# A change to a kernel

A Trainium2 kernel in raw Bass. Each change is traced through the code before it is run; then its result is given, and at the end why.

## The inputs

From the reference program:

~~~python
kernel_name = 'mk_conv_seq_d1_conv_nhwc512_0f6552'
_drawn_inputs = setup_inputs
def setup_inputs(seed: int = 0):
    np.random.seed(seed)
    _w = jnp.asarray
    def _rec_inputs():
        import jax
        import jax.numpy as jnp
        _gk = jax.random.key(seed)
        x = -0.0001748 + 1 * jax.random.normal(jax.random.fold_in(_gk, 1), (16, 30, 30, 512), jnp.float32)
        return x
    x = _rec_inputs()
    def _L0_conv_setup():
        import jax, jax.numpy as jnp
        import numpy as np
        D_MODEL = 512
        NUM_HEADS = 8
        BIAS_SIZE = 2 * 30 - 1
        LN_EPS = 1e-05
        def _spatial_bias_matrix(spatial_bias, H, W):
            idx = jnp.arange(H * W)
            hh, ww = (idx // W, idx % W)
            dist = jnp.abs(hh[:, None] - hh[None, :]) + jnp.abs(ww[:, None] - ww[None, :])
            return spatial_bias[:, 0][dist]
        key = jax.random.key(seed)
        ks = jax.random.split(key, 12)
        d = D_MODEL
        s = 1.0 / np.sqrt(d)
        inp = {'x': jax.random.normal(ks[0], (16, 30, 30, d), dtype=jnp.float32), 'wq': jax.random.normal(ks[1], (d, d), dtype=jnp.float32) * s, 'bq': jnp.zeros((d,), jnp.float32), 'wk': jax.random.normal(ks[2], (d, d), dtype=jnp.float32) * s, 'bk': jnp.zeros((d,), jnp.float32), 'wv': jax.random.normal(ks[3], (d, d), dtype=jnp.float32) * s, 'bv': jnp.zeros((d,), jnp.float32), 'wo': jax.random.normal(ks[4], (d, d), dtype=jnp.float32) * s, 'bo': jnp.zeros((d,), jnp.float32), 'ln_gamma': jnp.ones((d,), jnp.float32), 'ln_beta': jnp.zeros((d,), jnp.float32), 'spatial_bias': jax.random.normal(ks[5], (BIAS_SIZE, BIAS_SIZE), dtype=jnp.float32) * 0.02}
        return inp
    _L0_conv_all = _L0_conv_setup()
    _L0_conv_in = {k: v for k, v in _L0_conv_all.items() if k in ('wq', 'bq', 'wk', 'bk', 'wv', 'bv', 'wo', 'bo', 'ln_gamma', 'ln_beta', 'spatial_bias', )}
    del _L0_conv_all
    return {
        "x": x,
        "L0_conv_wq": _L0_conv_in["wq"],
        "L0_conv_bq": _L0_conv_in["bq"],
        "L0_conv_wk": _L0_conv_in["wk"],
        "L0_conv_bk": _L0_conv_in["bk"],
        "L0_conv_wv": _L0_conv_in["wv"],
        "L0_conv_bv": _L0_conv_in["bv"],
        "L0_conv_wo": _L0_conv_in["wo"],
        "L0_conv_bo": _L0_conv_in["bo"],
        "L0_conv_ln_gamma": _L0_conv_in["ln_gamma"],
        "L0_conv_ln_beta": _L0_conv_in["ln_beta"],
        "L0_conv_spatial_bias": _L0_conv_in["spatial_bias"],
    }
def setup_inputs(seed=0):
    import zlib
    import numpy as np
    out = dict(_drawn_inputs(seed))
    spreads = {'L0_conv_bq': (0.0, 0.8),
     'L0_conv_bk': (0.0, 2.0),
     'L0_conv_bv': (0.0, 0.1),
     'L0_conv_bo': (0.0, 0.1),
     'L0_conv_ln_gamma': (1.0, 0.2),
     'L0_conv_ln_beta': (0.0, 0.1)}
    factors = {'L0_conv_spatial_bias': 39.002}
    for name, (base, spread) in spreads.items():
        noise = np.random.default_rng([zlib.crc32(name.encode()), seed]).standard_normal(out[name].shape)
        drawn = base * np.exp(spread * noise) if base else spread * noise
        out[name] = jnp.asarray(drawn.astype(out[name].dtype))
    for name, factor in factors.items():
        out[name] = (out[name] * factor).astype(out[name].dtype)
    return out
~~~

## The kernel

This version passes the check below. Parts that the changes do not touch are left out, as marked.

~~~python
from contextlib import ExitStack
import concourse.bass as bass
from concourse import mybir
F32 = mybir.dt.float32
F32R = mybir.dt.float32r
ALU = mybir.AluOpType
ACT = mybir.ActivationFunctionType
B, GRID, D, HEADS = 16, 30, 512, 8
S = GRID * GRID
DK = D // HEADS
ROWS = 4
TT = ROWS * GRID
NT = -(-S // TT)
SP_ = NT * TT
LAST = S - (NT - 1) * TT
# ... lines 16 to 28 stand in the diff
TERMS = [(0, 0), (0, 1), (1, 0)]
QUERY, KEY = 0, 1
AHEAD = 3
EXP_AHEAD = 2
NORM_AHEAD = 1
BUFS = 4
PIECES = [(KEY, 0), (KEY, 1), (QUERY, 0), (QUERY, 1)]
# ... lines 36 to 45 left out
    return out
PLAN = [
    piece_steps(1, {6: 2, 7: 2, 8: 4, 10: 4, 11: 4}),
    piece_steps(2, {1: 2, 2: 1, 3: 1, 5: 2, 6: 1, 7: 1, 8: 2, 9: 2, 10: 2, 11: 2}),
    piece_steps(3, {1: 2, 2: 1, 3: 1, 5: 2, 6: 1, 7: 1, 8: 2, 9: 2, 10: 2, 11: 2}),
# ... lines 51 to 57 stand in the diff
    work = []
    p, v = divmod(u, PER_PAIR)
    if p == PAIRS - 1 and last and v > PER_GROUP and v % PER_GROUP in (1, 2):
        work += [("final", 2 * (v // PER_GROUP) - 2 + v % PER_GROUP - 1)]
    if p == 0:
        if v < NT // 2:
            work += [("value", 2 * v), ("value", 2 * v + 1)]
        if v % PER_GROUP == 1 and not first:
            work += [("out", v // 2), ("out", v // 2 + 1)]
    if not (p == PAIRS - 1 and last):
        work += PLAN[p].get(v, [])
    if u in XT_UNITS and not last:
        work += [("xt", XT_UNITS.index(u))]
    return work
PROLOGUE = [("first_xt", t) for t in range(NT)] + [("steps", 0, j, 0, KT) for j in range(len(PIECES))]
def bank_of(use):
    if use[0] == "xt":
        return 0
    if use[0] == "piece":
        return PIECE_BANKS[use[1]][use[2]]
    return use[1] % 2
def uses_of(works, bank=None):
# ... lines 80 to 85 left out
    return [w for w in uses if bank is None or bank_of(w) == bank]
def works_of(units, first=False, last=False):
    return [w for u in units for w in background(u, first, last)]
def his_of(uses):
    return sum(2 if w[0] == "piece" else 1 if w[0] in ("xt", "first_xt") else 0 for w in uses)
def counts(bank):
    lots = [uses_of(PROLOGUE, bank), uses_of(works_of(range(UNITS), first=True), bank),
# ... lines 93 to 95 left out
class Image:
    xt = "xt"
    def __init__(self, b, first=False, last=False):
        self.b, self.first, self.last = b, first, last
    def start(self, bank, what):
        before, in_first, in_middle = COUNTS[bank][what]
# ... lines 102 to 104 left out
    def use(self, use):
        bank = bank_of(use)
        return self.start(bank, 0) + self.uses(bank).index(use)
    def hi(self, use):
        bank = bank_of(use)
        uses = self.uses(bank)
        return self.start(bank, 1) + his_of(uses[:uses.index(use)])
    def uses_before_unit(self, u, bank):
        return self.start(bank, 0) + len(uses_of(works_of(range(u), self.first, self.last), bank))
    def unit(self, u):
        return self.b * UNITS + u
class Prologue:
    b, first, last = -1, True, False
    xt = "first_xt"
    def use(self, use):
        return uses_of(PROLOGUE, bank_of(use)).index(use)
    def hi(self, use):
        uses = uses_of(PROLOGUE, bank_of(use))
        return his_of(uses[:uses.index(use)])
def images(eng, body):
    body(Image(0, first=True))
    with eng.Fori(1, B - 1) as b:
        body(Image(b))
    body(Image(B - 1, last=True))
def attention_layernorm(nc, x, wq, bq, wk, bk, wv, bv, wo, bo, gamma, beta, spatial_bias, out):
    x_t = x.rearrange("b h w d -> b (h w) d")
    out_t = out.rearrange("b h w d -> b (h w) d")
    with ExitStack() as ctx:
        def sb(name, shape, dt=F32):
            return ctx.enter_context(nc.sbuf_tensor(name, shape, dt))
        def sem(name):
            return ctx.enter_context(nc.semaphore(name))
        def dram(name, shape, dt):
            return nc.dram_tensor(name, shape, dt, kind="Internal").ap()
        wqk_split = dram("wqk_split", [PAIRS, 128, 2, 2, KT, 128], F32)
        bias_grid = dram("bias_grid", [BIAS + 2, BIAS], F32)
        bias_by_w = dram("bias_by_w", [GRID, BIAS + 2, GRID], F32)
        wqk_sb = sb("wqk_sb", [128, 2, KT, 128], F32R)
        wv_sb = sb("wv_sb", [128, 2, KT, D], F32R)
        wo_sb = sb("wo_sb", [128, 2, KT, D], F32R)
        window = sb("window", [TT, WIN, GRID])
# ... lines 146 to 155 stand in the diff
        x_nat = y = tokens
        bv_all = sb("bv_all", [TT, D])
        bo_all = sb("bo_all", [TT, D])
        gamma_all = sb("gamma_all", [TT, D])
        beta_all = sb("beta_all", [TT, D])
# ... lines 161 to 177 stand in the diff
        wq_split = ctx_t[:, :, :, 0:D]
        s_ps = ctx.enter_context(nc.psum_tensor("s_ps", [128, 2, 2, 512], F32))
        t_ps = ctx.enter_context(nc.psum_tensor("t_ps", [128, 2, 512], F32))
        pv_ps = ctx.enter_context(nc.psum_tensor("pv_ps", [128, 512], F32))
        spare_ps = ctx.enter_context(nc.psum_tensor("spare_ps", [128, 512], F32))
# ... lines 183 to 196 left out
        window_in = sem("window_in")
        cleared = sem("cleared")
        ident_zero = sem("ident_zero")
        ident_ok = sem("ident_ok")
        scores_full = sem("scores_full")
        scores_min = sem("scores_min")
        exp_done = sem("exp_done")
        inv_done = sem("inv_done")
# ... lines 205 to 207 left out
        t0_moved = sem("t0_moved")
        t1_moved = sem("t1_moved")
        pv_full = sem("pv_full")
        ctx_hi = sem("ctx_hi")
        ctx_lo = sem("ctx_lo")
        bank_full = [sem("spare_full"), sem("side_full")]
        bank_hi = [sem("spare_hi"), sem("side_hi")]
        bank_free = [sem("spare_free"), sem("side_free")]
# ... lines 216 to 224 left out
        mean_done = sem("mean_done")
        eps_done = sem("eps_done")
# ... lines 227 to 232 left out
        def rows(t):
            return LAST if t == NT - 1 else TT
        banks = [spare_ps, pv_ps]
        def halves(ap):
            return ap.rearrange("p (a c) -> p a c", a=2)
# ... lines 238 to 244 stand in the diff
            cols = slice(PIECES[j][1] * HALF, PIECES[j][1] * HALF + HALF)
            for head in range(2):
                a, c = DK * head, DK * (1 - head)
                eng.dma_start(k_sb[c:c + DK, p % 2, head, :, cols].bitcast(F32),
                              k_sb[a:a + DK, p % 2, head, :, cols].bitcast(F32)).then_inc(k_copied, 16)
        def y_of(t, final):
            return last_tokens[0:rows(t), t, :] if final else y[0:rows(t), t % 2, :]
        @block.sync
        def _(sp):
            sp.dma_start(raw[0], wk.rearrange("(t p) n -> p t n", p=128)).then_inc(wk_raw, 16)
            sp.dma_start(line_raw[:, :], spatial_bias[:, 0:1].rearrange("a b -> b a"),
                         allow_slow_non_contiguous=True).then_inc(line_in, 16)
            for t in range(NT):
                sp.dma_start(first_x(t)[0:rows(t), :], x_t[0, t * TT:t * TT + rows(t), :]).then_inc(first_x_in[t], 16)
            sp.dma_start(raw[1], wq.rearrange("(t p) n -> p t n", p=128)).then_inc(wq_raw, 16)
            for dst, src in ((bk_col, bk), (bq_col, bq)):
                sp.dma_start(dst[:, :], src.rearrange("(t p) -> p t", p=128), allow_slow_non_contiguous=True
                             ).then_inc(columns_in, 16)
            sp.wait_ge(grid_made, 5)
            sp.dma_start(bias_grid, grid).then_inc(grid_kept, 16)
            for kind, src, kept, split in ((KEY, wk_split, wk_kept, 2), (QUERY, wq_split, wq_kept, 3)):
                sp.wait_ge(w_lo, split)
                for part in range(2):
                    for p in range(PAIRS):
                        sp.dma_start(wqk_split[p, :, kind, part, :, :],
                                     src[:, part, :, 128 * p:128 * p + 128].bitcast(F32)
                                     ).then_inc(kept, 16)
            for r, w in zip(raw, (wv, wo)):
                sp.dma_start(r, w.rearrange("(t p) n -> p t n", p=128)).then_inc(wvo_raw, 16)
            sp.wait_ge(grid_kept, 16)
            windows = bass.AP(tensor=bias_grid.tensor, offset=bias_grid.offset + GRID - 1,
                              ap=[[BIAS, BIAS + 2], [-1, GRID], [1, GRID]])
# ... lines 277 to 285 stand in the diff
            def load_x(b, t):
                sp.dma_start(x_nat[0:rows(t), t % 2, :], x_t[b, t * TT:t * TT + rows(t), :]).then_inc(x_in[t % 2], 16)
            def load_residual(b, t):
                sp.dma_start(y[0:rows(t), t % 2, :], x_t[b, t * TT:t * TT + rows(t), :]
                             ).then_inc(res_in[t % 2], 16)
# ... lines 291 to 293 left out
            def store(b, g):
                for t in (2 * g, 2 * g + 1):
                    sp.wait_ge(shifted, NT * b + t + 1)
                    sp.dma_start(out_t[b, t * TT:t * TT + rows(t), :], tokens[0:rows(t), t % 2, :]
                                 ).then_inc(stored[t % 2], 16)
                if g + 1 < NT // 2:
                    for i in range(2):
                        sp.wait_ge(stored[i], 16 * (NT // 2 * b + g + 1))
                        load_residual(b, 2 * g + 2 + i)
            def store_final(t):
                sp.wait_ge(shifted, NT * (B - 1) + t + 1)
                sp.dma_start(out_t[B - 1, t * TT:t * TT + rows(t), :], y_of(t, True)).then_inc(stored[t % 2], 16)
            def body(im):
                for u in range(UNITS):
                    if im.last and u == (PAIRS - 1) * PER_PAIR:
                        use = ("piece", PAIRS - 1, len(PIECES) - 1)
                        sp.wait_ge(bank_full[bank_of(use)], im.use(use) + 1)
                        for t in range(NT):
                            sp.dma_start(y_of(t, True), x_t[B - 1, t * TT:t * TT + rows(t), :]
                                         ).then_inc(res_in[t % 2], 16)
                    for work in background(u - 3, im.first, im.last) if u > 3 else []:
                        if work[0] == "final":
# ... lines 316 to 322 stand in the diff
                            copy_keys(sp, im, work[1], work[2])
                    if not im.last:
                        if u == XT_UNITS[0] - 8:
                            for t in range(2):
                                if im.first:
                                    sp.wait_ge(bank_full[t], COUNTS[t][0][0])
                                else:
                                    sp.wait_ge(stored[t], 16 * (NT // 2) * im.b)
                                    sp.nop(nofuse=True)
                                load_x(im.b + 1, t)
                        t = u - XT_UNITS[0] - 1
                        if 0 <= t < NT - 2:
                            sp.wait_ge(bank_full[0], im.use(("xt", t)) + 1)
                            load_x(im.b + 1, t + 2)
                        if t == NT - 1:
                            sp.wait_ge(bank_full[0], im.use(("xt", t)) + 1)
                            sp.nop(nofuse=True)
            images(sp, body)
            for u in range(UNITS - 3, UNITS + 1):
                for work in background(u, False, True):
                    if work[0] == "final":
                        store_final(work[1])
            for i in range(2):
                sp.wait_ge(stored[i], 16 * (NT // 2) * B)
        @block.tensor
        def _(pe):
            def xt_tile(im, t):
                bank, n = bank_of((im.xt, t)), im.use((im.xt, t))
                if not isinstance(n, int) or n:
                    pe.wait_ge(bank_free[bank], n)
                if isinstance(im, Prologue):
# ... lines 354 to 358 left out
                n_rows = rows(t) if isinstance(im, Prologue) else TT
                for k in range(KT):
                    last = pe.transpose(banks[bank][:, k * TT:k * TT + n_rows], tile[0:n_rows, 128 * k:128 * k + 128],
                                        ident[0:n_rows, 0:n_rows])
                last.then_inc(bank_full[bank], 1)
            def bank_wait(im, u, use):
                bank, n = bank_of(use), im.use(use)
# ... lines 366 to 377 stand in the diff
                for k in range(k0, k1):
                    for i, (a, c) in enumerate(TERMS):
                        last = pe.matmul(banks[bank][:, 0:HALF], wqk_sb[:, a, k, :],
                                         xt[:, c, k, half * HALF:half * HALF + HALF],
                                         start=(k == 0 and i == 0), stop=(k == KT - 1 and i == PARTS - 1))
                if k1 == KT:
                    last.then_inc(bank_full[bank], 1)
            def value_tile(im, u, t):
                bank_wait(im, u, ("value", t))
                if t == 0 and im.first:
                    pe.wait_ge(w_lo, 5)
                for k in range(KT):
                    for i, (a, c) in enumerate(TERMS):
                        last = pe.matmul(banks[t % 2][0:TT, :], xt[:, a, k, t * TT:t * TT + TT], wv_sb[:, c, k, :],
                                         start=(k == 0 and i == 0), stop=(k == KT - 1 and i == PARTS - 1))
                last.then_inc(bank_full[t % 2], 1)
            def out_tile(im, u, work):
                t = work[1]
                bank_wait(im, u, work)
                if work == ("out", 0):
                    pe.wait_ge(ctx_lo, GROUPS * im.b)
                if work[0] == "final" and t % 2 == 0:
                    pe.wait_ge(ctx_lo, GROUPS * (B - 1) + (PAIRS - 1) * NT // 2 + t // 2 + 1)
                for k in range(PAIRS):
                    for i, (a, c) in enumerate(TERMS):
                        last = pe.matmul(banks[t % 2][0:TT, :], ctx_t[:, a, k, t * TT:t * TT + TT], wo_sb[:, c, k, :],
                                         start=(k == 0 and i == 0), stop=(k == PAIRS - 1 and i == PARTS - 1))
                last.then_inc(bank_full[t % 2], 1)
            def scores(im, u, pieces_of):
                p, v = divmod(u % UNITS, PER_PAIR)
                t, head = divmod(v, 2)
                unit = im.unit(u)
                if v == 0:
                    for j in (2, 3):
                        use = ("piece", p, j)
                        pe.wait_ge(bank_free[bank_of(use)], pieces_of.use(use) + 1)
                    pair = PAIRS * im.b + u // PER_PAIR
# ... lines 415 to 442 stand in the diff
                if not isinstance(group, int) or group:
                    pe.wait_ge(ctx_lo, group)
                p = g // (NT // 2)
                n = GW if (g + 1) % (NT // 2) else GW - (TT - LAST)
                for k in range(NT):
                    for head in range(2):
                        f = (2 * p + head) * DK
                        last = pe.matmul(pv_ps[DK * head:DK * head + DK, 0:n], values[0:TT, k, f:f + DK],
                                         prob_t[:, head, k, 0:n], start=(k == 0), stop=(k == NT - 1),
                                         skip_group_check=True)
                last.then_inc(pv_full, 1)
            pe.wait_ge(ident_ok, 1)
            pro = Prologue()
            for work in PROLOGUE:
                if work[0] == "first_xt":
# ... lines 458 to 475 stand in the diff
                        elif work[0] == "steps":
                            steps(im, u, *work[1:])
                        elif work[0] == "value":
                            value_tile(im, u, work[1])
# ... lines 480 to 482 left out
            end = Image(B - 1, last=True)
            context(end, GROUPS - 1, end.uses_before_unit(UNITS, 1))
            for work in background(UNITS, False, True):
                out_tile(end, UNITS, work)
        @block.scalar
        def _(act):
            def weight_hi(dst, src, scale=1.0):
                nc.scalar.activation(dst, src, ACT.Copy, scale=scale).then_inc(w_hi, 1)
# ... lines 491 to 495 left out
            def xt_hi(im, t):
                m, bank = rows(t), bank_of((im.xt, t))
                act.wait_ge(bank_full[bank], im.use((im.xt, t)) + 1)
                nc.scalar.activation(xt[:, 0, :, t * TT:t * TT + m],
                                     banks[bank][:, 0:KT * TT].rearrange("p (k t) -> p k t", k=KT)[:, :, 0:m],
                                     ACT.Copy).then_inc(bank_hi[bank], 1)
            def piece_hi(im, p, j):
                kind, half = PIECES[j]
                cols = slice(half * HALF, half * HALF + HALF)
                bank = bank_of(("piece", p, j))
                act.wait_ge(bank_full[bank], im.use(("piece", p, j)) + 1)
                for head in range(2):
                    a = DK * head
                    dst = q_sb[a:a + DK, p % 2, head, cols] if kind == QUERY else k_sb[a:a + DK, p % 2, head, 0, cols]
                    bias = (bq_col if kind == QUERY else bk_col)[a:a + DK, p:p + 1]
                    nc.scalar.activation(dst, banks[bank][a:a + DK, 0:HALF], ACT.Identity, bias=bias
                                         ).then_inc(bank_hi[bank], 1)
                if half and not (im.last and p == PAIRS - 1 and kind == QUERY):
                    load_wqk(im, *((p, QUERY) if kind == KEY else ((p + 1) % PAIRS, KEY)))
# ... lines 515 to 535 stand in the diff
                nc.scalar.activation(ctx_t[:, 0, p, c:c + n], pv_ps[:, 0:n], ACT.Copy).then_inc(ctx_hi, 1)
            def load_wqk(im, p, kind):
                split = wqk_split[p, :, kind]
                if isinstance(im, Prologue) and kind == QUERY:
                    split = wq_split[:, :, :, 0:128].bitcast(F32)
# ... lines 541 to 544 left out
            act.wait_ge(wk_kept, 16 * 2 * PAIRS)
# ... lines 546 to 553 left out
            act.wait_ge(bq_scaled, 1)
            for j in range(2, 4):
                act.wait_ge(wq_kept, 16 * 2 * PAIRS)
                piece_hi(pro, 0, j)
            for u in range(EXP_AHEAD):
# ... lines 559 to 566 stand in the diff
                    for work in background(u, im.first, im.last):
                        if work[0] == "xt":
                            xt_hi(im, work[1])
                    if not (im.last and u + EXP_AHEAD >= UNITS):
                        exponentials(im, u + EXP_AHEAD)
                    for work in background(u, im.first, im.last):
# ... lines 573 to 575 left out
            context_hi(Image(B - 1, last=True), GROUPS - 1)
        @block.vector
        def _(dve):
            dve.wait_ge(line_in, 16)
            nc.vector.memset(grid[:, 0:2 * BIAS], 0.0).then_inc(grid_made, 1)
            pitch = grid.ap[0][0]
            centre = (GRID + 1) * BIAS + GRID - 1
# ... lines 583 to 595 stand in the diff
            weight_lo(1, wqk_sb[:, 1, :, :], wqk_sb[:, 0, :, :], raw[0][:, :, 0:128], 1.0)
            dve.wait_ge(w_lo, 1)
            dve.nop(nofuse=True).then_inc(wqk_in, 16)
            weight_lo(2, wk_split[:, 1], wk_split[:, 0], raw[0], 1.0)
            weight_lo(3, wq_split[:, 1], wq_split[:, 0], raw[1], -float(DK) ** -0.5)
# ... lines 601 to 603 left out
            def xt_lo(im, t):
                m, bank = rows(t), bank_of((im.xt, t))
                dve.wait_ge(bank_hi[bank], im.hi((im.xt, t)) + 1)
                nc.vector.tensor_tensor(xt[:, 1, :, t * TT:t * TT + m],
                                        banks[bank][:, 0:KT * TT].rearrange("p (k t) -> p k t", k=KT)[:, :, 0:m],
                                        xt[:, 0, :, t * TT:t * TT + m].bitcast(F32), ALU.subtract
                                        ).then_inc(bank_free[bank], 1)
            def piece_lo(im, p, j):
                kind, half = PIECES[j]
                cols = slice(half * HALF, half * HALF + HALF)
                for head in range(2):
                    a, c = DK * head, DK * (1 - head)
                    bank = bank_of(("piece", p, j))
                    dve.wait_ge(bank_hi[bank], im.hi(("piece", p, j)) + head + 1)
                    if kind == QUERY:
                        hi, lo = q_sb[a:a + DK, p % 2, head, cols], q_sb[c:c + DK, p % 2, head, cols]
                    else:
                        hi, lo = k_sb[a:a + DK, p % 2, head, 0, cols], k_sb[a:a + DK, p % 2, head, 1, cols]
                    bias = (bq_col if kind == QUERY else bk_col)[a:a + DK, p:p + 1]
                    nc.vector.scalar_tensor_tensor(out=lo, in0=banks[bank][a:a + DK, 0:HALF], scalar=bias,
                                                   in1=hi.bitcast(F32), op0=ALU.add, op1=ALU.subtract
                                                   ).then_inc(bank_free[bank] if head else lo_a, 1)
# ... lines 626 to 632 stand in the diff
            def biased_scores(im, u):
                unit = im.unit(u)
                t = u % PER_PAIR // 2
                dve.wait_ge(scores_full, unit + 1)
# ... lines 637 to 655 stand in the diff
                dve.wait_ge(ctx_hi, GROUPS * im.b + g + 1)
                nc.vector.tensor_tensor(ctx_t[:, 1, p, c:c + n], pv_ps[:, 0:n],
                                        ctx_t[:, 0, p, c:c + n].bitcast(F32), ALU.subtract).then_inc(ctx_lo, 1)
            def out_sum(im, work):
                t, final = work[1], work[0] == "final"
                y = y_of(t, final)
                i, m, n = t % 2, rows(t), NT * (im.b if final else im.b - 1) + t + 1
                use = im.use(work)
                dve.wait_ge(bank_full[i], use + 1)
                dve.wait_ge(res_bias, n)
                nc.vector.tensor_tensor(y, banks[i][0:m, :], y, ALU.add).then_inc(bank_free[i], 1)
                dve.wait_ge(bank_free[i], use + 1)
# ... lines 668 to 671 left out
            def out_norm(b, t, final=False):
                i, m, n = t % 2, rows(t), NT * b + t + 1
                y = y_of(t, final)
                dve.wait_ge(rstd_done, n)
                nc.vector.tensor_scalar(y, y, mean_var[0:m, i, 0:1], rstd[0:m, i:i + 1],
                                        ALU.subtract, ALU.mult).then_inc(normed, 1)
# ... lines 678 to 680 left out
            nc.vector.memset(prob[:, :, S:SP_], 0.0).then_inc(cleared, 1)
            for j in range(2):
                piece_lo(pro, 0, j)
            weight_lo(4, wv_sb[:, 1, :, :], wv_sb[:, 0, :, :], raw[0], 1.0)
            weight_lo(5, wo_sb[:, 1, :, :], wo_sb[:, 0, :, :], raw[1], 1.0)
            dve.wait_ge(w_lo, 5)
            nc.vector.memset(values[:, NT - 1, :], 0.0).then_inc(cleared, 1)
# ... lines 688 to 695 stand in the diff
                invert_sum(Image(0, first=True), u)
# ... lines 697 to 710 stand in the diff
                    for work in works:
                        if work[0] == "xt":
                            xt_lo(im, work[1])
                    for work in works:
                        if work[0] == "steps" and work[4] == KT:
# ... lines 716 to 718 left out
                        elif work[0] in ("out", "final"):
                            out_sum(im, work)
                    for work in background(u - 1, im.first, im.last) if u else []:
                        if work[0] == "final":
                            out_norm(B - 1, work[1], final=True)
                    if not im.first and u % PER_GROUP == 2 and u < PER_PAIR:
                        for t in (u // 2 - 1, u // 2):
                            out_norm(im.b - 1, t)
            images(dve, body)
            context_lo(Image(B - 1, last=True), GROUPS - 1)
            for work in background(UNITS, False, True):
                out_sum(Image(B - 1, last=True), work)
            for work in background(UNITS, False, True):
                out_norm(B - 1, work[1], final=True)
# ... lines 733 to 740 stand in the diff
            pool.wait_ge(small_in, 16 * 4)
            def add_bias(t, final=False):
                y = y_of(t, final)
                nc.gpsimd.tensor_tensor(y, y, bo_all[0:rows(t), :], ALU.add).then_inc(res_bias, 1)
            def reciprocal_std(b, t):
                i, m, n = t % 2, rows(t), NT * b + t + 1
                pool.wait_ge(mean_done, n)
                nc.gpsimd.tensor_tensor(var_eps[0:m, i:i + 1], mean_var[0:m, i, 1:2], eps_col[0:m, :], ALU.add
                                        ).then_inc(eps_done, 1)
                pool.wait_ge(eps_done, n)
                nc.gpsimd.tensor_tensor(rstd[0:m, i:i + 1], var_eps[0:m, i:i + 1], minus_half[0:m, :], ALU.pow
                                        ).then_inc(rstd_done, 1)
            def scale_shift(b, t, final=False):
                m, n, y = rows(t), NT * b + t + 1, y_of(t, final)
# ... lines 755 to 757 left out
                nc.gpsimd.tensor_tensor(y, y, beta_all[0:m, :], ALU.add).then_inc(shifted, 1)
            with pool.Fori(0, B - 1) as b:
# ... lines 760 to 768 left out
            for i in range(2):
                pool.wait_ge(res_in[i], 16 * (NT // 2) * B)
            for t in range(NT):
                add_bias(t, final=True)
# ... lines 773 to 780 left out
class Before:
    def __init__(self, im):
        self.b = im.b - 1
# ... lines 784 to 800 left out
~~~

## The check

Each version is built for the chip and then run in the instruction-level simulator with its race detector on. The run must end, and the outputs must be finite and agree with the reference within bounds. A version can fail by a data race, a semaphore race, a deadlock, NaN or inf, wrong values, a read of memory that it has not written, or a refusal by the build. The simulator fills memory that was never written with NaN and refuses most reads of bytes that still belong to an earlier tile.

## Change 1, to the kernel above

~~~diff
--- before.py
+++ after.py
@@ -16,13 +16,16 @@
 HALF = S // 2
 KT = D // 128
 PAIRS = HEADS // 2
-UNITS = PAIRS * NT * 2
-PER_PAIR = NT * 2
+PER_PAIR = NT * 2 - 1
+UNITS = PAIRS * PER_PAIR
 GROUPS = PAIRS * NT // 2
 PER_GROUP = 4
+TAIL = PER_PAIR - 1
+HEAD_ROWS = 64
+TAIL_ROWS = HEAD_ROWS + LAST
 GW = 2 * TT
 BIAS = 2 * GRID - 1
-WIN = 2 * NT * ROWS - ROWS - 2
+WIN = 2 * (NT - 1) * ROWS - 2
 EPS = 1e-5
 BIG = 3.0e38
 PARTS = 3
@@ -51,7 +54,15 @@
     piece_steps(0, {1: 2, 2: 2, 5: 2, 6: 1, 7: 1, 8: 2, 9: 2, 10: 2, 11: 2}),
 ]
 PIECE_BANKS = [(1, 0, 1, 0), (0, 1, 1, 0), (0, 0, 1, 0), (0, 0, 1, 0)]
-XT_UNITS = list(range(3 * PER_PAIR - 4, 3 * PER_PAIR + 4))
+XT_UNITS = list(range(3 * PER_PAIR - 3, 3 * PER_PAIR + 5))
+def group_of(u):
+    return u // PER_PAIR * (NT // 2) + u % PER_PAIR // PER_GROUP
+def ends_group(u):
+    return u % PER_PAIR % PER_GROUP == 0
+def units_of_groups(g):
+    return g // (NT // 2) * PER_PAIR + g % (NT // 2) * PER_GROUP
+def unit_rows(u):
+    return TAIL_ROWS if u % PER_PAIR == TAIL else TT
 def background(u, first, last):
     if u == UNITS:
         return [("final", NT - 2), ("final", NT - 1)] if last else []
@@ -146,10 +157,11 @@
         with nc.sbuf_tensor("last_tokens", [TT, NT, D], F32) as last_tokens:
             pass
         xt = sb("xt", [128, 2, KT, SP_], F32R)
+        tail_window = sb("tail_window", [128, GRID, GRID])
         values = sb("values", [128, NT, D])
         q_sb = sb("q_sb", [128, 2, 2, SP_], F32R)
         k_sb = sb("k_sb", [128, 2, 2, 2, S], F32R)
-        prob = sb("prob", [TT, BUFS, SP_])
+        prob = sb("prob", [TAIL_ROWS, BUFS, SP_])
         prob_t = sb("prob_t", [TT, 2, NT, GW])
         ctx_t = sb("ctx_t", [128, 2, PAIRS, SP_], F32R)
         tokens = sb("tokens", [TT, 2, D])
@@ -161,17 +173,17 @@
         bq_col = sb("bq_col", [128, PAIRS])
         bk_col = sb("bk_col", [128, PAIRS])
         ident = sb("ident", [128, 128])
-        row_min = sb("row_min", [TT, 4])
-        row_sum = sb("row_sum", [TT, 4])
-        row_inv = sb("row_inv", [TT, 4])
+        row_min = sb("row_min", [TAIL_ROWS, 4])
+        row_sum = sb("row_sum", [TAIL_ROWS, 4])
+        row_inv = sb("row_inv", [TAIL_ROWS, 4])
         stats = sb("stats", [TT, 2, 6])
         mean_var = sb("mean_var", [TT, 2, 2])
         var_eps = sb("var_eps", [TT, 2])
         rstd = sb("rstd", [TT, 2])
-        minus_half = sb("minus_half", [TT, 1])
-        eps_col = sb("eps_col", [TT, 1])
-        line_raw = sb("line_raw", [1, BIAS])
-        grid = prob_t[0:1, :, :, :].rearrange("p h a b -> p (h a b)")[:, 0:(BIAS + 2) * BIAS]
+        constants = sb("constants", [TT, 2])
+        minus_half, eps_col = constants[:, 0:1], constants[:, 1:2]
+        flat = prob_t[0:1, :, :, :].rearrange("p h a b -> p (h a b)")
+        grid, line_raw = flat[:, 0:(BIAS + 2) * BIAS], flat[:, (BIAS + 2) * BIAS:(BIAS + 3) * BIAS]
         raw = [values[:, 0:KT, :], values[:, KT:2 * KT, :]]
         wk_split = k_sb[:, :, :, :, :].rearrange("p b h q s -> p (b h q s)")[:, 0:2 * KT * D].rearrange(
             "p (a k n) -> p a k n", a=2, k=KT)
@@ -238,7 +250,7 @@
         def first_x(t):
             if t < 2:
                 return x_nat[:, t, :]
-            return prob[:, :, :].rearrange("p b s -> p (b s)")[:, (t - 2) * D:(t - 1) * D]
+            return prob[0:TT, :, :].rearrange("p b s -> p (b s)")[:, (t - 2) * D:(t - 1) * D]
         def copy_keys(eng, im, p, j):
             use = ("piece", p, j)
             eng.wait_ge(bank_free[bank_of(use)], im.use(use) + 1)
@@ -277,9 +289,15 @@
             sp.dma_start(bias_by_w.rearrange("w h v -> h w v"), windows, allow_slow_non_contiguous=True).then_inc(by_w_kept, 16)
             sp.wait_ge(by_w_kept, 16)
             for hh in range(ROWS):
-                r0 = ROWS - 1 - hh
+                r0 = 2 * ROWS - 1 - hh
                 sp.dma_start(window[hh * GRID:(hh + 1) * GRID, :, :], bias_by_w[:, r0:r0 + WIN, :]
                              ).then_inc(window_in, 16)
+            sp.wait_ge(cleared, 1)
+            for head in range(2):
+                for hh in range(LAST // GRID):
+                    row, r0 = HEAD_ROWS * head + GRID * hh, ROWS - 1 - hh
+                    sp.dma_start(tail_window[row:row + GRID, :, :], bias_by_w[:, r0:r0 + GRID, :]
+                                 ).then_inc(window_in, 16)
             for dst, src in ((bv_all, bv), (bo_all, bo), (gamma_all, gamma), (beta_all, beta)):
                 sp.dma_start(dst[:, :], src.rearrange("(a d) -> a d", a=1).broadcast_to([TT, D])
                              ).then_inc(small_in, 16)
@@ -316,7 +334,7 @@
                             store_final(work[1])
                     if u == 0 and not im.first:
                         residuals(im.b - 1, 0)
-                    if not im.first and u % PER_GROUP == 3 and u < PER_PAIR:
+                    if not im.first and u % PER_GROUP == 3 and u <= PER_PAIR:
                         store(im.b - 1, u // PER_GROUP)
                     for work in background(u - 1, im.first, im.last) if u else []:
                         if work[0] == "steps" and work[4] == KT and PIECES[work[2]][0] == KEY:
@@ -366,12 +384,16 @@
                 if not isinstance(n, int) or n:
                     pe.wait_ge(bank_free[bank], n)
                 if bank == 1 and u is not None and not (im.first and u < PER_GROUP):
-                    pe.wait_ge(ctx_lo, GROUPS * im.b + u // PER_GROUP)
+                    pe.wait_ge(ctx_lo, GROUPS * im.b + group_of(u))
             def steps(im, u, p, j, k0, k1):
                 kind, half = PIECES[j]
                 bank = bank_of(("piece", p, j))
                 if k0 == 0:
                     bank_wait(im, u, ("piece", p, j))
+                    if p == 0:
+                        other = [(im.xt, t) for t in range(NT // 2 * (half + 1)) if bank_of((im.xt, t)) != bank]
+                        for use in other[-1:]:
+                            pe.wait_ge(bank_free[1 - bank], im.use(use) + 1)
                     if half == 0:
                         pe.wait_ge(wqk_in, 32 * (PAIRS * (im.b + 1 if p == 0 else im.b) + p)
                                    + (16 if kind == KEY else 32))
@@ -415,28 +437,32 @@
                     pe.wait_ge(k_copied, 64 * (pair + 1))
                 if not isinstance(unit, int) or unit >= 2:
                     pe.wait_ge(scores_min, unit - 1)
+                blocks = [(head, t * TT, TT)] if v < TAIL else [(1, t * TT - HEAD_ROWS, TAIL_ROWS), (0, t * TT, HEAD_ROWS)]
                 for half in range(2):
-                    for part in range(2):
-                        last = pe.matmul(s_ps[0:TT, u % 2, half, 0:HALF],
-                                         q_sb[:, p % 2, head, t * TT:t * TT + TT],
-                                         k_sb[:, p % 2, head, part, half * HALF:half * HALF + HALF],
-                                         start=(part == 0), stop=(part == 1))
+                    for head, q0, n in blocks:
+                        for part in range(2):
+                            last = pe.matmul(s_ps[0:n, u % 2, half, 0:HALF],
+                                             q_sb[:, p % 2, head, q0:q0 + n],
+                                             k_sb[:, p % 2, head, part, half * HALF:half * HALF + HALF],
+                                             start=(part == 0), stop=(part == 1), skip_group_check=v == TAIL)
                 last.then_inc(scores_full, 1)
             def transposes(im, u):
                 unit = im.unit(u)
                 pe.wait_ge(prob_done, unit + 1)
+                n = unit_rows(u)
                 for k in range(NT):
                     if k % 4 == 0 and (not isinstance(unit, int) or unit):
                         pe.wait_ge((t0_moved, t1_moved)[k // 4], unit)
-                    last = pe.transpose(t_ps[0:TT, k // 4, k % 4 * TT:k % 4 * TT + TT],
-                                        prob[:, u % BUFS, k * TT:k * TT + TT], ident[0:TT, 0:TT])
+                    last = pe.transpose(t_ps[0:TT, k // 4, k % 4 * 128:k % 4 * 128 + n],
+                                        prob[0:n, u % BUFS, k * TT:k * TT + TT], ident[0:n, 0:n])
                     if k == 3:
                         last.then_inc(t0_full, 1)
                 last.then_inc(t1_full, 1)
             def context(im, g, side_uses):
                 group = GROUPS * im.b + g
-                pe.wait_ge(t0_moved, PER_GROUP * (group + 1))
-                pe.wait_ge(t1_moved, PER_GROUP * (group + 1))
+                units = UNITS * im.b + units_of_groups(g + 1)
+                pe.wait_ge(t0_moved, units)
+                pe.wait_ge(t1_moved, units)
                 pe.wait_ge(bank_free[1], side_uses)
                 if g == 0:
                     pe.wait_ge(bank_free[0], im.use(("value", NT - 2)) + 1)
@@ -458,18 +484,18 @@
                     xt_tile(pro, work[1])
                 else:
                     steps(pro, None, *work[1:])
-            pe.wait_ge(cleared, 5)
+            pe.wait_ge(cleared, 6)
             for u in range(AHEAD):
                 scores(Image(0, first=True), u, pro)
             def body(im):
                 for u in range(UNITS):
-                    if u % PER_GROUP == 0 and u:
-                        context(im, u // PER_GROUP - 1, im.uses_before_unit(u, 1))
+                    if not (im.last and u + AHEAD >= UNITS):
+                        scores(im, u + AHEAD, im)
+                    if ends_group(u) and u:
+                        context(im, group_of(u) - 1, im.uses_before_unit(u, 1))
                     if u == 0 and not im.first:
                         context(Before(im), GROUPS - 1, im.uses_before_unit(0, 1))
                     transposes(im, u)
-                    if not (im.last and u + AHEAD >= UNITS):
-                        scores(im, u + AHEAD, im)
                     for work in background(u, im.first, im.last):
                         if work[0] == "xt":
                             xt_tile(im, work[1])
@@ -515,21 +541,25 @@
             def exponentials(im, u):
                 unit = im.unit(u)
                 act.wait_ge(scores_min, unit + 1)
-                s = u % 4
-                nc.scalar.activation(prob[:, u % BUFS, 0:S], prob[:, u % BUFS, 0:S], ACT.Exp, scale=-1.0,
-                                     bias=row_min[:, s:s + 1], accum_out=row_sum[:, s:s + 1]).then_inc(exp_done, 1)
+                s, n = u % 4, unit_rows(u)
+                nc.scalar.activation(prob[0:n, u % BUFS, 0:S], prob[0:n, u % BUFS, 0:S], ACT.Exp, scale=-1.0,
+                                     bias=row_min[0:n, s:s + 1], accum_out=row_sum[0:n, s:s + 1]).then_inc(exp_done, 1)
             def move_transposes(im, u):
                 t, head = divmod(u % PER_PAIR, 2)
                 unit = im.unit(u)
-                c, m = t % 2 * TT, rows(t)
+                c = t % 2 * TT
                 for half, (full, moved) in enumerate(((t0_full, t0_moved), (t1_full, t1_moved))):
                     act.wait_ge(full, unit + 1)
-                    group = GROUPS * im.b + u // PER_GROUP
-                    if half == 0 and u % PER_GROUP == 0 and (not isinstance(group, int) or group):
+                    group = GROUPS * im.b + group_of(u)
+                    if half == 0 and ends_group(u) and (not isinstance(group, int) or group):
                         act.wait_ge(pv_full, group)
-                    nc.scalar.activation(prob_t[:, head, 4 * half:4 * half + 4, c:c + m],
-                                         t_ps[0:TT, half, 0:4 * TT].rearrange("p (k t) -> p k t", k=4)[:, :, 0:m],
-                                         ACT.Copy).then_inc(moved, 1)
+                    if t < NT - 1:
+                        dst = prob_t[:, head, 4 * half:4 * half + 4, c:c + TT]
+                        src = t_ps[0:TT, half, :].rearrange("p (k t) -> p k t", k=4)[:, :, 0:TT]
+                    else:
+                        dst = prob_t[:, :, 4 * half:4 * half + 4, c:c + LAST]
+                        src = t_ps[0:TT, half, :].rearrange("p (k h t) -> p h k t", k=4, h=2)[:, :, :, 0:LAST]
+                    nc.scalar.activation(dst, src, ACT.Copy).then_inc(moved, 1)
             def context_hi(im, g):
                 p, c, n = group_columns(g)
                 act.wait_ge(pv_full, GROUPS * im.b + g + 1)
@@ -559,8 +589,8 @@
                 exponentials(Image(0, first=True), u)
             def body(im):
                 for u in range(UNITS):
-                    if u % PER_GROUP == 0 and u:
-                        context_hi(im, u // PER_GROUP - 1)
+                    if ends_group(u) and u:
+                        context_hi(im, group_of(u) - 1)
                     if u == 0 and not im.first:
                         context_hi(Before(im), GROUPS - 1)
                     move_transposes(im, u)
@@ -583,13 +613,14 @@
             for n, (sh, sw) in enumerate(((1, 1), (1, -1), (-1, 1), (-1, -1))):
                 quadrant = bass.AP(tensor=grid.tensor, offset=grid.offset + centre,
                                    ap=[[pitch, 1], [sh * BIAS, GRID], [sw, GRID]])
-                by_distance = bass.AP(tensor=line_raw[:, :].tensor, offset=0, ap=[[BIAS, 1], [1, GRID], [1, GRID]])
+                by_distance = bass.AP(tensor=line_raw.tensor, offset=line_raw.offset, ap=[[pitch, 1], [1, GRID], [1, GRID]])
                 dve.wait_ge(grid_made, n + 1)
                 nc.vector.tensor_scalar(quadrant, by_distance, -1.0, None, ALU.mult).then_inc(grid_made, 1)
             def weight_lo(n, dst, hi, src, scale):
                 dve.wait_ge(w_hi, n)
                 nc.vector.scalar_tensor_tensor(out=dst, in0=src, scalar=scale, in1=hi.bitcast(F32), op0=ALU.mult,
                                                op1=ALU.subtract).then_inc(w_lo, 1)
+            nc.vector.memset(tail_window[:, :, :], 0.0).then_inc(cleared, 1)
             nc.vector.memset(q_sb[:, :, :, S:SP_].bitcast(F32), 0.0).then_inc(cleared, 1)
             nc.vector.memset(xt[:, :, :, S:SP_].bitcast(F32), 0.0).then_inc(cleared, 1)
             nc.vector.memset(ctx_t[:, :, :, S:SP_].bitcast(F32), 0.0).then_inc(cleared, 1)
@@ -626,7 +657,7 @@
             def value_move(im, t):
                 dve.wait_ge(bank_full[t % 2], im.use(("value", t)) + 1)
                 if t == 0 and im.first:
-                    dve.wait_ge(cleared, 5)
+                    dve.wait_ge(cleared, 6)
                 m = rows(t)
                 nc.vector.tensor_tensor(values[0:m, t, :], banks[t % 2][0:m, :], bv_all[0:m, :],
                                         ALU.add).then_inc(bank_free[t % 2], 1)
@@ -637,19 +668,20 @@
                 if not isinstance(unit, int) or unit >= BUFS:
                     dve.wait_ge(t1_full, unit + 1 - BUFS)
                 dve.nop(nofuse=True)
-                w0 = WIN - GRID - ROWS * t
+                n, w0 = unit_rows(u), WIN - GRID - ROWS * t
+                bias = window[:, w0:w0 + GRID, :] if t < NT - 1 else tail_window[0:n, :, :]
                 nc.vector.tensor_tensor_reduce(
-                    halves(prob[:, u % BUFS, 0:S]), s_ps[0:TT, u % 2, :, 0:HALF],
-                    halves(window[:, w0:w0 + GRID, :].rearrange("p a c -> p (a c)")),
-                    1.0, BIG, ALU.add, ALU.min, row_min[:, u % 4:u % 4 + 1]).then_inc(scores_min, 1)
+                    halves(prob[0:n, u % BUFS, 0:S]), s_ps[0:n, u % 2, :, 0:HALF],
+                    halves(bias.rearrange("p a c -> p (a c)")),
+                    1.0, BIG, ALU.add, ALU.min, row_min[0:n, u % 4:u % 4 + 1]).then_inc(scores_min, 1)
             def invert_sum(im, u):
-                s = u % 4
+                s, n = u % 4, unit_rows(u)
                 dve.wait_ge(exp_done, im.unit(u) + 1)
-                nc.vector.reciprocal(row_inv[:, s:s + 1], row_sum[:, s:s + 1]).then_inc(inv_done, 1)
+                nc.vector.reciprocal(row_inv[0:n, s:s + 1], row_sum[0:n, s:s + 1]).then_inc(inv_done, 1)
             def normalise(im, u):
-                s = u % 4
+                s, n = u % 4, unit_rows(u)
                 dve.wait_ge(inv_done, im.unit(u) + 1)
-                nc.vector.tensor_scalar(prob[:, u % BUFS, 0:S], prob[:, u % BUFS, 0:S], row_inv[:, s:s + 1], None,
+                nc.vector.tensor_scalar(prob[0:n, u % BUFS, 0:S], prob[0:n, u % BUFS, 0:S], row_inv[0:n, s:s + 1], None,
                                         ALU.mult).then_inc(prob_done, 1)
             def context_lo(im, g):
                 p, c, n = group_columns(g)
@@ -688,8 +720,8 @@
             dve.wait_ge(small_in, 16 * 4)
             for j in range(2, 4):
                 piece_lo(pro, 0, j)
-            dve.wait_ge(window_in, 16 * ROWS)
-            dve.wait_ge(cleared, 5)
+            dve.wait_ge(window_in, 16 * (ROWS + 2 * LAST // GRID))
+            dve.wait_ge(cleared, 6)
             for u in range(AHEAD):
                 biased_scores(Image(0, first=True), u)
             for u in range(NORM_AHEAD):
@@ -697,14 +729,14 @@
                 normalise(Image(0, first=True), u)
             def body(im):
                 for u in range(UNITS):
-                    if u % PER_GROUP == 0 and u:
-                        context_lo(im, u // PER_GROUP - 1)
-                    if u == 0 and not im.first:
-                        context_lo(Before(im), GROUPS - 1)
                     if not (im.last and u + NORM_AHEAD >= UNITS):
                         invert_sum(im, u + NORM_AHEAD)
                     if not (im.last and u + NORM_AHEAD >= UNITS):
                         normalise(im, u + NORM_AHEAD)
+                    if ends_group(u) and u:
+                        context_lo(im, group_of(u) - 1)
+                    if u == 0 and not im.first:
+                        context_lo(Before(im), GROUPS - 1)
                     if not (im.last and u + AHEAD >= UNITS):
                         biased_scores(im, u + AHEAD)
                     works = background(u, im.first, im.last)
@@ -733,8 +765,8 @@
         @block.gpsimd
         def _(pool):
             nc.gpsimd.memset(ident[:, :], 0.0).then_inc(ident_zero, 1)
-            nc.gpsimd.memset(minus_half[:, :], -0.5).then_inc(ident_zero, 1)
-            nc.gpsimd.memset(eps_col[:, :], EPS).then_inc(ident_zero, 1)
+            nc.gpsimd.memset(minus_half, -0.5).then_inc(ident_zero, 1)
+            nc.gpsimd.memset(eps_col, EPS).then_inc(ident_zero, 1)
             pool.wait_ge(ident_zero, 3)
             nc.gpsimd.affine_select(out=ident[:, :], in_=ident[:, :], compare_op=ALU.not_equal, fill=1.0, base=0,
                                     pattern=[[-1, 128]], channel_multiplier=1).then_inc(ident_ok, 1)
~~~

### Trace

**Step 1. Hunks in order.**
- Constants: `PER_PAIR` = 15, `UNITS` = 60, `TAIL` = 14, `TAIL_ROWS` = 124, `WIN` = 54.
- `XT_UNITS` becomes 42..49; four unit/group helpers are added.
- SBUF: `tail_window`; `prob` and `row_*` get 124 rows; `constants` holds two columns; `line_raw` moves into `prob_t`.
- `first_x`: slices `prob[0:TT]`.
- SP: `r0`, tail loads after `cleared`, `store` bound `<=`.
- PE: `bank_wait`, a new wait in `steps`, tail blocks in `scores`, 128-column transposes, `context` counts, `scores` moved first in the body.
- ACT: row counts, tail move, group tests.
- DVE: AP of `line_raw`, memset of `tail_window`, `cleared` 6, tail bias, `context_lo` after `normalise`.
- Pool: memsets of the two constant columns.

**Step 2. Space.** Bytes per partition:
- `wqk_sb` 4096, `wv_sb` and `wo_sb` 32768, `window` 54*30*4 = 6480.
- `xt` 30720, with `last_tokens` (16384) released and overlaid by it.
- `tail_window` 3600, `values` 16384, `q_sb` 15360, `k_sb` 28800, `prob` 15360, `prob_t` 15360, `ctx_t` 30720, `tokens` 4096.
- Four row constants 8192, `ident` 512, the other small tensors 168.

The sum is 212616. The Trainium skill's SBUF page gives about 208 KiB usable, which is 212992. Rounding each small tensor and both windows up to 32 bytes gives 212832, still inside. `tail_window` comes after `xt`, so the overlay of `last_tokens` stays within `xt`.

**Step 3. Bias indices.** The grid centre is row 31, so query row qh and key row kh need row 31 - qh + kh.
- Ordinary unit: `r0` = 7-hh and `w0` = 24-4t add to 31-(4t+hh). At t=6, `w0` = 0; at t=0 the slice is 24..54. The largest `r0` is 7, and 7+54 = 61 = BIAS+2, in bounds.
- Tail: qh = 28+hh needs 3-hh, which is `ROWS - 1 - hh`. Rows 0..59 and 64..123 are loaded; rows 60..63 keep the memset's zeros.

**Step 4. Setup order.** Could a tail load land before the memset? SP does `wait_ge(cleared, 1)`, and the first `cleared` increment in DVE's order is the `tail_window` memset, which sits before any `weight_lo` call, so nothing circular holds it. The printed increments are six: tail, q, xt, ctx, prob, values. The readers wait for 6. `window_in` gets 4+4 DMAs, and `16 * (ROWS + 2 * LAST // GRID)` is 16*8 = 128: the full total, so no partial completion meets it.

`line_raw` takes elements 3599..3657 of 3840 in `prob_t` row 0, beyond `grid`. DVE waits `line_in` before reading, and the AP uses its own offset and pitch. ACT's first `prob_t` write needs `t0_full`, then `prob_done`, hence DVE past all of this; SP passed `grid_kept` before the windows.

**Step 5. Tail scores.** v=14 gives t=7. The blocks are head 1, q columns 776..899, output rows 0..123; then head 0, columns 840..903, rows 0..63. Does the second block destroy the first? The PSUM page says a `first_mm` clears the bank's bits over the written quadrants, here 0 and 1 only. Head 1 has finished both parts by then. Rows 64..123 keep head 1, tokens 840..899; rows 0..59 get head 0; rows 60..63 come from `q_sb` columns 900..903, zeroed by `cleared`. Head 1's rows 0..63 are overwritten, not added to. Matmuls finish in program order, and `scores_full` is on the last. Both row operands use all 128 partitions, so no row tiles differ. Output starts are partition 0.

The zero rows give score 0, bias 0 and sum 900: finite.

**Step 6. Softmax and transpose.** `prob[0:124]`, `s_ps[0:124]` and `tail_window[0:124]` agree in shape; ordinary units use 120 and `window` has 120 rows. Padding columns `S:SP_` are cleared for every `prob` row. Transposes write 120 partitions at `k % 4 * 128`, up to 384+124 = 508 of 512, in one bank per half.

The tail move reads `(k h t)` with t=64, columns 0..59 for head 0 and 64..123 for head 1, all written, into `prob_t[:, :, k, 120:180]`. Source and destination both order as head, k, t. The group-3 context uses n = 240-60 = 180, so columns 180..239 are unread.

**Step 7. Group counts.** `ends_group` holds at v = 0, 4, 8, 12. `context(3)` runs at u=15 and waits `units_of_groups(4)` = 15 moves; g=15 waits 60. A middle trip at u=8 waits 8 for g=1. `move_transposes(15)` waits `pv_full` 4, met by a context that PE issues before `transposes(15)`. Slots: 60 is divisible by 4 and by 2, so `u % BUFS`, `u % 4` and `u % 2` continue across images.

**Step 8. Reordered streams: a cycle?** At trip u PE does `scores(u+3)`, context, `transposes(u)`.
- `scores(u+3)` needs `biased_scores(u+1)`, from DVE trip u-2.
- The context needs moves through u-1 and bank-1 frees from earlier trips.
- `transposes(u)` needs `normalise(u)`, DVE trip u-1.
- DVE trip u needs exp(u+1) from ACT trip u-1, then `ctx_hi`, which ACT gives at the head of trip u, then `scores(u+3)`, already issued, and `t1_full` through u-1.

All edges point backwards. At u=12, `scores(15)` waits pieces whose last steps are at v=11, and `k_copied` from SP's trips 8 and 9; SP's store at 7 depends on DVE trip 6. At u=57 the same holds for the next image.

**Step 9. xt tiles shifted.** Tiles 0..3 run at 42..45; p=0 piece 0 starts at u=46 in bank 1, and `bank_free[1 - bank]` waits for tile 3's low part, freed in DVE trip 45. Tiles 4..7 run at 46..49 (v=1..4) in bank 0; piece 1 starts at v=5 in bank 0, where `bank_wait` covers them. Is old `xt` still needed? The last pieces of pair 3 read it at u=41, before tile 0's transpose in PE order. In the prologue, tiles alternate banks; the added wait covers the other bank. SP loads two tiles at u=34, after the u=15 store, and the rest at 43..48.

**Step 10. Boundary work of 15 units.** Out tiles run at v=1, 5, 9, 13; `out_norm` at 2, 6, 10, 14; stores at 3, 7, 11, 15. The `<=` keeps the last. Final tiles run at v=5, 6, 9, 10, 13, 14 and UNITS, giving 0..7; `group_of(60)` = 16 matches all contexts. Out tiles 6 and 7 read `ctx_t` at u=13, before group 3's context at u=15 rewrites those columns. Bank-1 pieces span v=1-3, 5-7, 8-9 or 10-11, none across 4, 8, 12. The omitted counting lines cannot be checked; the printed uses are consistent with them.

**Step 11. Weighing.** No fault has been found. The riskiest new access is the second tail matmul over rows 0..63 of a bank holding head 1; the quadrant extent of `first_mm` and PE order close it. Space is the tightest margin by the sums above. The forecast is a pass.

Verdict before the run: it passes the check (chance of passing: 84 in 100).

### Result

The version failed with a data race.

~~~text
RaceCondition: Single-core race (core 0)
WRITE(mean_var) without proper synchronization with prior op READ(mean_var) which is Pool instruction #651, but this WRITE is only synchronized with Pool instructions through #650.
Prior Instruction I-10411 :  PL TensorTensor wait:S[mean_done]>=126 out=[dt.float32@var_eps_set+1:[[2, 120], [1, 1]]] in=[dt.float32@mean_var_set+3:[[4, 120], [1, 1]], dt.float32@constants_set+1:[[2, 120], [1, 1]]] op=AluOpType.add  update:S[eps_done]++1
Current Instruction I-10226 : DVE BNStatsAggregate out=[dt.float32@mean_var_set+2:[[4, 60], [1, 2]]] in=[dt.float32@stats_set+6:[[12, 60], [1, 6]]]  update:S[mean_done]++1
~~~

## Trying a fix

The Pool read, I-10411, waits `mean_done` 126 = 8*15+5+1: `reciprocal_std` for token tile 5 of image 15, slot 1. The DVE write, I-10226, fills that slot over 60 rows, so it aggregates tile 7, and is covered only through Pool #650. In DVE's body a final tile is normalised one trip later, from `background(u - 1, ...)`. `PER_PAIR = NT * 2 - 1` puts tile 5 at v=14, u=59, the last trip; the trip that would normalise it is gone. After the loop only `background(UNITS, ...)`, tiles 6 and 7, is handled. Thus `out_norm` of tile 5 and its `rstd_done` 126 wait are never issued, and `normed` stays one short. Repair must supply both before tile 7's `out_sum`; the drain after `images(dve, body)` is the place. SP's drain already starts at `UNITS - 3`.

~~~diff
--- before.py
+++ after.py
@@ -759,4 +759,7 @@
             images(dve, body)
             context_lo(Image(B - 1, last=True), GROUPS - 1)
+            for work in background(UNITS - 1, False, True):
+                if work[0] == "final":
+                    out_norm(B - 1, work[1], final=True)
             for work in background(UNITS, False, True):
                 out_sum(Image(B - 1, last=True), work)
~~~

`background(59, False, True)` yields tile 5 alone, so `normed` gets its missing increment and DVE waits for `rstd_done` 126, which Pool gives after the reported read, before tile 7 writes `mean_var`. The wait needs tile 5's statistics, from trip 59. `context_lo` stays first, so PE's last products are not held. No space changes. A hidden second fault in left-out Pool lines is the remaining risk, a small one. Chance of passing: 91 in 100.

The patched version passed the check.

The pass confirms that the missing call accounted for the race and that the forecast's hidden second fault did not appear; the patched version was not run on a chip. The patch cures the fault: it restores tile 5's arithmetic along with the wait, and gives up no part of the change; tile 5 is normalised before tile 6's `out_sum`. The printed lines show no other place to mend.

## Why change 1 failed

The deciding rule is the message's: a DVE write into `mean_var` needs a wait that covers Pool's last read of that slot. Before the change `PER_PAIR` = 16 and `UNITS` = 64, so tile 5 was summed at u=62 and trip 63 normalised it. The wait on `rstd_done` in that call stood ahead of tile 7's statistics; the calls for tiles 6 and 7 come after both of their `out_sum` calls and could not replace it.

On a chip, by the code alone, the result would be harmed too: no other printed line applies mean and rstd to tile 5. What the omitted `normed` waits would then do is not run.

The trace in hindsight. Step 10 went wrong. It listed "Final tiles run at v=5, 6, 9, 10, 13, 14 and UNITS, giving 0..7" and stopped at the PE work, taking it that each tile's later DVE call follows. It checked `out_norm` only for ordinary tiles, "at 2, 6, 10, 14". Putting the step's own v=14, equal to u=59, into the printed `for work in background(u - 1, im.first, im.last) if u else []` shows it missed, and the code after the loop of the failing version does not pick it up.

Step 8 traced edges between trips of the loop bodies, not the code after them, and did not visit the `rstd_done` wait before `mean_var` is reused.

Step 10's list of bank-1 spans is also wrong. By `PLAN` and `PIECE_BANKS`, with four k steps to a piece taken in order, bank-1 pieces run at v=1-2, 8, 8-9 and 10, and the spans 1-3 and 5-7 belong to bank 0. Its conclusion that none crosses 4, 8 or 12 still holds.

Step 11's "No fault has been found" rests on the gaps of steps 8 and 10. The space sum of step 2 and the bias indices of step 3 recount correctly, and the patched version passed with both unchanged.

To carry over. When a change shortens an unrolled schedule, take each work item near the new end and follow it through every consumer that lags by one or more trips, into the code after the loop. A call lost there takes with it its work and any wait on another engine that it holds.
